# A change to a kernel

A Trainium2 kernel in raw Bass. Each change is traced through the code before it is run; then its result is given, and at the end why.

## The inputs

From the reference program:

~~~python
kernel_name = 'mk_cond_resid_d2_seqx_r8_66e575'
~~~

The reference program's inputs, by name, type and shape:

~~~text
x: float32 [8, 128, 512]
itok_B_0_15: int32 [8]
itok_Bx16_0_63: int32 [8, 16]
itok_B_207_1644: int32 [8]
L0_cond_weight: float32 [16, 512, 512]
L1_cond_Wq: float32 [4096, 512]
L1_cond_Wk: float32 [1024, 512]
L1_cond_Wv: float32 [1024, 512]
L1_cond_Wo: float32 [512, 4096]
L1_cond_q_norm_w: float32 [128]
L1_cond_k_norm_w: float32 [128]
L1_cond_k_cache: float32 [64, 32, 8, 128]
L1_cond_v_cache: float32 [64, 32, 8, 128]
~~~

## The kernel

This version passes the check below. Parts that the changes do not touch are left out, as marked.

~~~python
from contextlib import ExitStack
import numpy as np
import concourse.bass as bass
from concourse import mybir
F32 = mybir.dt.float32
F32R = mybir.dt.float32r
BF16 = mybir.dt.bfloat16
F16 = mybir.dt.float16
I32 = mybir.dt.int32
ALU = mybir.AluOpType
ACT = mybir.ActivationFunctionType
P = 128
NB = 8
NK = 8
G = 4
HID = 512
D = 128
NT = 4
NPG = 16
PSZ = 32
KEYS = 640
NU = NB * NK
EPS = 1e-6
WC = 512
NWC = 10
NWS = 13
NWR = 3
N_WARM = 44
MAGIC = 12582912.0
MASKED = 1e30
TWO_PI_1 = 6.28125
TWO_PI_2 = 0.0019350051879882812
TWO_PI_3 = 3.0199159819567027e-07
HALF_PI = 1.5707963267948966
PI_IN = 3.1415925
ANG_SIN, ANG_COS = 7, 9
ROPE_DVE = 13
ROOT_D = float(np.sqrt(D))
T_BANK = (0, 1, 0, 0, 1)
NA = 12
PS = 4096.0
RING = 6
COPY_SP = (1, 1, 1, 1, 1, 1, 2, 2, 2, 2, 2, 2, 1, 1, 1, 1)
COPY_ACT = (1, 1, 1, 1, 1, 1, 1, 1, 1, 1, 0, 0, 0, 0, 0, 0)
NGRP = NPG // 4
HI_ACT = {(0, 6): (1, 0), (0, 7): (1, 1), (0, 8): (1, 1), (0, 9): (2, 0),
          (1, 0): (-5, 0), (1, 1): (-4, 0), (1, 2): (-4, 1),
          0: (-6, 0), 1: (-5, 0), 2: (-4, 0), 3: (-2, 0), 4: (-2, 1), 5: (-2, 0),
          6: (-1, 0), 7: (0, 0), 8: (0, 1), 9: (1, 1)}
LO_DVE = {(0, 6): (1, 1), (0, 7): (1, 1), (0, 9): (2, 1),
          5: (-2, 1), 7: (0, 1)}
LO_POOL = {(0, 8): (1, 1), (1, 0): (-5, 1), (1, 1): (-4, 1), (1, 2): (-3, 0),
           0: (-6, 1), 1: (-5, 1), 2: (-4, 1), 3: (-2, 1), 4: (-1, 0), 6: (-1, 1),
           8: (1, 0), 9: (2, 0)}
LOAD_AT = {(1, 0): -6, (1, 1): -6, (1, 2): -5, (1, 3): -4, (1, 4): -3, (1, 5): -3,
           0: -7, 1: -6, 2: -5, 3: -5, 4: -4, 5: -3, 6: -2, 7: -1, 8: -1, 9: 0}
BESIDE = (3, 4, 5, 9)
RAW_PLACE = {0: 0, 1: 1, 2: 2, 6: 0, 7: 1, 8: 2}
RAW_BEFORE = {6: 0, 7: 1, 8: 2, 10: 7, 11: 8, 12: 6}
def at_period(table, period, slot=None):
    found = []
    for hk in range(NK):
        for c in range(NWC):
            if hk == 0 and not (0, c) in table or not ((hk, c) in table or c in table):
                continue
            at = table[(hk, c)] if (hk, c) in table else table[c]
            if at == (period - NB * hk if slot is None else (period - NB * hk, slot)):
                found.append((hk, c))
    return found
def copies_of(period, act=False):
    if not 0 <= period < len(COPY_SP):
        return []
    first = sum(COPY_SP[:period]) + sum(COPY_ACT[:period]) + (COPY_SP[period] if act else 0)
    return [((NA + k // NGRP) % NB, k % NGRP)
            for k in range(first, first + (COPY_ACT if act else COPY_SP)[period])]
def copied_from(b):
    return 2 * (NA // NB + (b < NA % NB))
def build(nc, x, xt, lw, wall, kv, ids_lens, table, pages, qkw, consts, iota, out):
    with ExitStack() as ctx:
        def sb(name, shape, dt=F32):
            return ctx.enter_context(nc.sbuf_tensor(name, shape, dt))
        def pb(name, shape, dt=F32):
            return ctx.enter_context(nc.psum_tensor(name, shape, dt))
        def sem(name):
            return ctx.enter_context(nc.semaphore(name))
        def slots(name, n):
            return [sem(f"{name}{i}") for i in range(n)]
        xh = sb("xh", [P, 4, NB * P], F32R)
        xl = sb("xl", [P, 4, NB * P], F32R)
# ... lines 90 to 92 left out
        wraw = sb("wraw", [P, NWR, WC])
        first = sb("first", [P, 5 * HID])
        tab = sb("tab", [P, NB, 4, D])
        mask = sb("mask", [P, 2, KEYS], BF16)
        iot = sb("iot", [NB, NT * P], F16)
        lenc = sb("lenc", [NB, 1], I32)
        lencf = sb("lencf", [NB, 1])
        raw = sb("raw", [P, 4 * HID + 256])
# ... lines 101 to 107 left out
        kl = sb("kl", [P, 2, KEYS], F32R)
        vh = sb("vh", [P, 2, NT, D], F32R)
        vl = sb("vl", [P, 2, NT, D], F32R)
        vnh = sb("vnh", [P, 3, D], F32R)
        vnl = sb("vnl", [P, 3, D], F32R)
# ... lines 113 to 127 left out
        rc = sb("rc", [P, 2, G])
        il = sb("il", [P, 2 * NB], I32)
        tabb = sb("tabb", [P, NB * NT], I32)
        page = sb("page", [1, NB * NPG + NB], I32)
        cst = sb("cst", [P, 3 + 64])
        rowsb = cst[:, 0:3]
        ilf = sb("ilf", [P, 2 * NB])
        lenf = ilf[:, NB:2 * NB]
        posf = sb("posf", [P, NB])
        tabf = sb("tabf", [P, NB * NT])
        kidx = sb("kidx", [P, NA * NT], I32)
        inv_s = cst[:, 3:67]
        side = turned[:, :, :].rearrange("p t n -> p (t n)").bitcast(F32)
        w_beside = (side[:, 0:WC], pr[:, 2, 0:WC], pr[:, 3, 0:WC], side[:, WC:2 * WC])
        qkw_s = acc[:, NB - 4, 0:2 * D]
        qw_s, kw_s = qkw_s[:, 0:D], qkw_s[:, D:2 * D]
        ang = pr[:, 0, 0:512].rearrange("p (b f) -> p b f", b=NB)
        rnd = pr[:, 1, 0:512].rearrange("p (b f) -> p b f", b=NB)
        sn = acc[:, NB - 2, :].rearrange("p (b f) -> p b f", b=NB)
        cs = acc[:, NB - 3, :].rearrange("p (b f) -> p b f", b=NB)
        xts = first[:, 0:HID].rearrange("p (t n) -> p t n", t=4)
        lws = first[:, HID:5 * HID].rearrange("p (t n) -> p t n", t=4)
        upper = pr[:, G:2 * G, :].rearrange("p g k -> p (g k)")
        lws1 = upper[:, 0:2048].rearrange("p (t n) -> p t n", t=4)
        xts1 = upper[:, 2048:2560].rearrange("p (t n) -> p t n", t=4)
        rawk = [raw[:, 2 * HID * n:2 * HID * n + HID] for n in range(2)]
        rawv = [raw[:, 2 * HID * n + HID:2 * HID * (n + 1)].rearrange("p (t d) -> p t d", t=NT)
                for n in range(2)]
        upper16 = raw[:, 2 * HID:2 * HID + G * KEYS // 2].bitcast(F16).rearrange(
            "p (g k) -> p g k", g=G)
        def plane(a):
            return a.bitcast(F16).rearrange("p (t n) -> p t n", t=5)
        ring_rest = pr[:, RING:2 * G, :].rearrange("p g k -> p (g k)")
        planes = ((plane(first[:, 0:5 * HID // 2]), plane(first[:, 5 * HID // 2:5 * HID])),
                  (plane(ring_rest), turned[:, :, :]))
        S = pb("S", [P, 2, 512])
        T = pb("T", [P, 2, 512])
        O = pb("O", [P, 512])
        Q = pb("Q", [P, 512])
        KV = pb("KV", [P, 512])
        Y = pb("Y", [P, 512])
        d_ids, d_small, d_tab, d_page, d_iota = (sem("d_ids"), sem("d_small"), sem("d_tab"),
                                                 sem("d_page"), sem("d_iota"))
        d_w, d_xt, d_x, d_rawk, d_rawv = (slots("d_w", NWC), slots("d_xt", 2), slots("d_x", 2),
                                          slots("d_rawk", 2), slots("d_rawv", 2))
        d_lw = [slots("d_lwa", 4), slots("d_lwb", 4)]
        d_out = sem("d_out")
        d_copy = slots("d_copy", NB)
        d_k, d_v, d_lenc, d_rows, d_mask = (sem("d_k"), sem("d_v"), sem("d_lenc"), sem("d_rows"),
                                            slots("d_mask", 2))
        d_t1 = [slots("d_t1a", G), slots("d_t1b", G)]
        d_t2 = [slots("d_t2a", G), slots("d_t2b", G)]
        c_id0, c_ident, c_mhalf, c_mask_new = (sem("c_id0"), sem("c_ident"), sem("c_mhalf"),
                                               sem("c_mask_new"))
        c_ilf, c_tabf, c_kidx, c_pos, c_ang, c_sin, c_cos = (
            sem("c_ilf"), sem("c_tabf"), sem("c_kidx"), sem("c_pos"), sem("c_ang"), sem("c_sin"),
            sem("c_cos"))
        c_rope, c_ropep, c_ropew, c_lenc, c_rows = (sem("c_rope"), sem("c_ropep"), sem("c_ropew"),
                                                    sem("c_lenc"), sem("c_rows"))
        l_mm, l_add, l_t, l_hi, l_lo = (sem("l_mm"), sem("l_add"), sem("l_t"), sem("l_hi"),
                                        sem("l_lo"))
        w_hi, w_lo = slots("w_hi", NWC), slots("w_lo", NWC)
        p_q, p_kv, p_qt, p_kt, p_s, p_t, p_pv, p_y = (
            sem("p_q"), sem("p_kv"), sem("p_qt"), sem("p_kt"), sem("p_s"), sem("p_t"), sem("p_pv"),
            sem("p_y"))
        a_sqk, a_vn, a_sqq, a_exp, a_kc, a_kn, a_q, a_p, a_o = (
            sem("a_sqk"), sem("a_vn"), sem("a_sqq"), sem("a_exp"), sem("a_kc"), sem("a_kn"),
            sem("a_q"), sem("a_p"), sem("a_o"))
        v_max, v_rc, v_qm1, v_qm2, v_km, v_vn, v_kadd = (
            sem("v_max"), sem("v_rc"), sem("v_qm1"), sem("v_qm2"), sem("v_km"), sem("v_vn"),
            sem("v_kadd"))
        v_kn, v_q, v_p, v_o, v_y = sem("v_kn"), sem("v_q"), sem("v_p"), sem("v_o"), sem("v_y")
        g_vhi, g_vlo, g_kc, g_qadd, g_var, g_rst, g_norm = (
            sem("g_vhi"), sem("g_vlo"), sem("g_kc"), sem("g_qadd"), sem("g_var"), sem("g_rst"),
            sem("g_norm"))
        v_sm, a_f1, v_f2, g_pl = sem("v_sm"), sem("a_f1"), sem("v_f2"), sem("g_pl")
        copy = nc.dram_tensor("cache_rows", (2 * NK, NB, NPG, PSZ * D), F32, kind="Internal").ap()
        mask_rows = nc.dram_tensor("mask_rows", (NB, NT * P), BF16, kind="Internal").ap()
# ... lines 206 to 208 left out
        def bc(src, n):
            return src.unsqueeze(0).broadcast_to([P, n])
        def slot(u, g):
            return (u % 2) * G + g if u < NA else (G * (u - NA) + g) % RING
        def lower16(u, g):
            return pr[:, slot(u, g), 0:KEYS // 2].bitcast(F16)
        def raw_at(u):
            return u % 2 if u < NA else 0
        def taken(u):
            return 16 * ((u - NA) // 2 + 1)
        def l0_in(b):
            return (xts1, lws1) if b == 1 else (xts, lws)
        def l0_bank(b):
            return Y[:, :] if b <= 3 else KV[:, :]
        def w_cols(hk, c):
            n = (NWC * hk + c) % NWS
            return slice(n * WC, (n + 1) * WC)
        def w_raw(hk, c):
            if hk == 0 and c in BESIDE:
                return w_beside[BESIDE.index(c)]
            n = NWC * hk + c
            return wraw[:, RAW_PLACE.get(n, n % NWR), :]
        def x_cols(b):
            return slice(b * P, (b + 1) * P)
        def halves(a):
            return a.rearrange("p (h f) -> p h f", h=2)
        block = ctx.enter_context(nc.Block())
        @block.sync
        def _(e):
            def load_x(b):
                if b >= 2:
                    e.wait_ge(l_mm, b if b > 2 else 1)
                xs, ws = l0_in(b)
                e.dma_start(xs, xt[b]).then_inc(d_xt[b % 2], 16)
                if b == 0:
                    e.wait_ge(d_page, 16)
                e.load(id_reg, page[0:1, NB * NPG + b:NB * NPG + b + 1])
                number = e.snap(id_reg, min_val=0, max_val=15)
                for t in range(4):
                    e.dma_start(ws[:, t, :],
                                lw[bass.ds(number, 1), t * P:(t + 1) * P, :].rearrange(
                                    "a p n -> (a p) n")).then_inc(d_lw[b % 2][t], 16)
                if NB - 4 <= b < NB - 1:
                    e.wait_ge(c_rope, ROPE_DVE)
                    e.wait_ge(c_ropep, 3)
                if b >= 2:
                    e.wait_ge(l_add, b - 1)
                e.dma_start(acc[:, b, :], x[b]).then_inc(d_x[b % 2], 16)
            def load_w(hk, c):
                n = NWC * hk + c
                if n >= NWR and not (hk == 0 and c in BESIDE):
                    old, oc = divmod(RAW_BEFORE.get(n, n - NWR), NWC)
                    e.wait_ge(w_lo[oc], old + 1)
                e.dma_start(w_raw(hk, c), wall[hk, :, c * WC:(c + 1) * WC]).then_inc(d_w[c], 16)
            def load_kt(v, t):
                if v >= 2 and t == 0:
                    e.wait_ge(g_kc, v - 1)
                hk, b = divmod(v, NB)
                first_page = NPG * b + 4 * t
                e.load(kt_regs, page[0:1, first_page:first_page + 4])
                numbers = [e.snap(r, min_val=0, max_val=63) for r in kt_regs]
                for j in range(4):
                    k = 4 * t + j
                    e.dma_start(
                        rawk[v % 2][:, k * PSZ:(k + 1) * PSZ],
                        kv[2 * hk + 1, bass.ds(numbers[j], 1), :].rearrange("a (p n) -> (a p) n", p=P)
                    ).then_inc(d_rawk[v % 2], 16)
            def copy_pages(b, t):
                first_page = NPG * b + 4 * t
                e.load(kt_regs, page[0:1, first_page:first_page + 4])
                numbers = [e.snap(r, min_val=0, max_val=63) for r in kt_regs]
                for j in range(4):
                    e.dma_start(
                        copy[copied_from(b):2 * NK, b, 4 * t + j, :],
                        kv[copied_from(b):2 * NK, bass.ds(numbers[j], 1), :].rearrange(
                            "r a n -> (r a) n")
                    ).then_inc(d_copy[b], 16)
            def load_k(v):
                hk, b = divmod(v, NB)
                if v < NA + NB:
                    e.wait_ge(d_copy[b], 16 * NPG)
                e.wait_ge(g_kc, NA - 1 if v == NA else v)
                e.dma_start(rawk[0].rearrange("d (k r) -> d k r", r=PSZ),
                            copy[2 * hk + 1, b].rearrange("k (d r) -> d k r", r=PSZ)).then_inc(d_k, 16)
            def load_v(v):
                hk, b = divmod(v, NB)
                if v < NA + NB:
                    e.wait_ge(d_copy[b], 16 * NPG)
                e.wait_ge(g_vlo, NA - 1 if v == NA else v)
                e.dma_start(rawv[0], copy[2 * hk, b].rearrange("k (r d) -> (k r) d", d=D).rearrange(
                    "(t p) d -> p t d", p=P)).then_inc(d_v, 16)
            def turn_upper(u, g):
                if g == 0:
                    if u == NA:
                        e.wait_ge(l_mm, NB)
                    elif u == NA + 1:
                        e.wait_ge(p_t, 5 * NA)
                    else:
                        e.wait_ge(a_p, 5 * (u - 2) + 5)
                e.wait_ge(a_f1, G * (u - NA) + g + 1)
                e.dma_start_transpose(planes[u % 2][0][:, :, g * P:(g + 1) * P], upper16[:, g, :]
                                      ).then_inc(d_t1[u % 2][g], 16)
            def turn_lower(u, g):
                if g == 0:
                    if u == NA:
                        e.wait_ge(l_mm, NB)
                    elif u >= NA + 2:
                        e.wait_ge(g_pl, 5 * (u - 2 - NA) + 5)
                e.wait_ge(v_f2, G * (u - NA) + g + 1)
                e.dma_start_transpose(planes[u % 2][1][:, :, g * P:(g + 1) * P], lower16(u, g)
                                      ).then_inc(d_t2[u % 2][g], 16)
            def store(w):
                e.wait_ge(v_y, w + 1)
                e.dma_start(out[w % NB], acc[:, w % NB, :]).then_inc(d_out, 16)
            def next_weights(i):
                for hk, c in at_period(LOAD_AT, i):
                    load_w(hk, c)
            def load_mask(u):
                if u >= 2:
                    e.wait_ge(v_max, 4 * (u - 1))
                e.dma_start(mask[:, u % 2, 0:NT * P], bc(mask_rows[u % NB], NT * P)
                            ).then_inc(d_mask[u % 2], 16)
            e.dma_start(il[:, :], bc(ids_lens, 2 * NB)).then_inc(d_ids, 16)
            e.dma_start(lenc[:, :], ids_lens[NB:2 * NB].unsqueeze(1)).then_inc(d_lenc, 16)
            load_x(0)
            for t in range(NT):
                load_kt(0, t)
            load_w(0, 5)
            e.wait_ge(c_rows, 1)
            e.dma_start(mask_rows, mask[0:NB, 1, 0:NT * P]).then_inc(d_rows, 16)
            load_x(1)
            e.wait_ge(d_rows, 16)
            load_mask(0)
            load_mask(1)
            for t in range(NT):
                load_kt(1, t)
            load_x(2)
            for c in range(6, NWC):
                load_w(0, c)
            for i in range(0, NA):
                if i + 1 >= 2:
                    load_mask(i + 1)
                if i + 2 < NA:
                    for t in range(NT):
                        load_kt(i + 2, t)
                if i + 3 < NB:
                    load_x(i + 3)
                if i + 2 >= NA:
                    load_k(i + 2)
                next_weights(i)
                for b, t in copies_of(i):
                    copy_pages(b, t)
            for i in range(NA, NU + 2):
                if NA <= i - 1 < NU:
                    for g in (2, 3):
                        turn_upper(i - 1, g)
                        turn_lower(i - 1, g)
                if i + 1 < NU:
                    load_mask(i + 1)
                if i + 2 < NU:
                    load_k(i + 2)
                for b, t in copies_of(i):
                    copy_pages(b, t)
                if i < NU:
                    for g in (0, 1):
                        turn_upper(i, g)
                        turn_lower(i, g)
                    load_v(i)
                    next_weights(i)
                if i - 3 >= NU - NB:
                    store(i - 3)
            store(NU - 1)
            e.wait_ge(d_out, 16 * NB)
        @block.gpsimd
        def _(e):
            def gather_v(v, t):
                if t == 0:
                    e.wait_ge(c_kidx, 2)
                    if v >= 2:
                        e.wait_ge(g_vlo, v - 1)
                e.indirect_dma_start(
                    out=rawv[v % 2][:, t, :], out_offset=None,
                    in_=kv.rearrange("c a (r d) -> (c a r) d", d=D),
                    in_offset=bass.IndirectOffsetOnAxis(
                        ap=kidx[:, NT * v + t:NT * v + t + 1], axis=0)
                ).then_inc(d_rawv[v % 2], 16)
            def minus(dst, src, hi):
                return e.tensor_tensor(dst, src, hi.bitcast(F32), ALU.subtract)
            def split_w(period, place):
                for hk, c in at_period(LO_POOL, period, place):
                    e.wait_ge(w_hi[c], hk + 1)
                    minus(wl[:, w_cols(hk, c)], w_raw(hk, c), wh[:, w_cols(hk, c)]
                          ).then_inc(w_lo[c], 1)
            def norm(u, g):
                e.wait_ge(v_rc, 2 * u + (2 if g == 3 else 1))
                e.tensor_scalar(pr[:, slot(u, g), :], pr[:, slot(u, g), :], rc[:, u % 2, g:g + 1],
                                1.0, ALU.mult, ALU.mult).then_inc(g_norm, 1)
            def p_lo(u, t):
                i = 5 * u + t
                if t == 0:
                    for g in range(G):
                        e.wait_ge(d_t2[u % 2][g], taken(u))
                e.wait_ge(p_pv, i - 2)
                if u == NA and t < 3:
                    e.wait_ge(v_p, 5 * NA)
                e.tensor_scalar(ptl[:, i % 3, :], planes[u % 2][1][:, t, :], 1.0 / PS, 1.0,
                                ALU.mult, ALU.mult).then_inc(g_pl, 1)
            def values_hi(u):
                if u < NA:
                    e.wait_ge(d_rawv[u % 2], 64 * (u // 2 + 1))
                else:
                    e.wait_ge(d_v, 16 * (u - NA + 1))
                if u >= 2:
                    e.wait_ge(p_pv, 5 * (u - 1))
                e.tensor_scalar(vh[:, u % 2, :, :], rawv[raw_at(u)], 1.0, 1.0, ALU.mult, ALU.mult
                                ).then_inc(g_vhi, 1)
            def values_lo(u):
                e.wait_ge(g_vhi, u + 1)
                minus(vl[:, u % 2, :, :], rawv[raw_at(u)], vh[:, u % 2, :, :]).then_inc(g_vlo, 1)
            def keys_lo(j):
                e.wait_ge(a_kc, j + 1)
                if j >= 2:
                    e.wait_ge(p_s, 4 * (j - 1))
                minus(kl[:, j % 2, 0:512], rawk[raw_at(j)], kh[:, j % 2, 0:512]).then_inc(g_kc, 1)
            def q_sum(j):
                e.wait_ge(v_qm2, j + 1)
                e.tensor_tensor(m1[:, :, :], m1[:, :, :], m2[:, :, :], ALU.add).then_inc(g_qadd, 1)
            def scales(j):
                s = slice(0, G + 1)
                e.wait_ge(a_sqk, j + 1)
                e.wait_ge(a_sqq, j + 1)
                e.tensor_scalar(var[:, j % 2, s], ssq[:, j % 2, s], 1.0, D * EPS, ALU.mult, ALU.add
                                ).then_inc(g_var, 1)
                e.wait_ge(g_var, j + 1)
                e.tensor_tensor(rst[:, j % 2, s], var[:, j % 2, s], mhalf[:, s], ALU.pow
                                ).then_inc(g_rst, 1)
            def rope_part(n, part):
                src = sn if part < 2 else cs
                wt, scale = ((qw_s, -1.0), (kw_s, ROOT_D))[n]
                half = slice(64 * (part % 2), 64 * (part % 2) + 64)
                dst = tab[:, 2:NB, 2 * n + (part < 2), half]
                wv = wt[:, half].unsqueeze(1).broadcast_to([P, NB - 2, 64])
                e.wait_ge(c_sin if part < 2 else c_cos, 1)
                e.wait_ge(d_small, 16)
                e.tensor_tensor(dst, src[:, 2:NB, :], wv, ALU.mult).then_inc(c_ropew, 1)
                e.wait_ge(c_ropew, {0: 1, 2: 2, 3: 3}[part])
                e.tensor_scalar(dst, dst, -scale if part == 1 else scale, 1.0, ALU.mult,
                                ALU.mult).then_inc(c_ropep, 1)
            e.memset(ident[:, :], 0.0).then_inc(c_id0, 1)
            e.wait_ge(c_id0, 1)
            e.affine_select(out=ident[:, :], in_=ident[:, :], compare_op=ALU.not_equal, fill=1.0,
                            base=0, pattern=[[-1, P]], channel_multiplier=1).then_inc(c_ident, 1)
            e.memset(mhalf[:, :], -0.5).then_inc(c_mhalf, 1)
            e.memset(mask[:, :, NT * P:KEYS], 0.0).then_inc(c_mask_new, 1)
            e.wait_ge(c_mhalf, 1)
            for i in range(-1, NA + 1):
                j = i + 1
                if 0 <= i < NA:
                    values_hi(i)
                    values_lo(i)
                if 0 < j < NA:
                    gather_v(j, 0)
                    gather_v(j, 1)
                keys_lo(j)
                split_w(i, 0)
                q_sum(j)
                scales(j)
                if i < 0:
                    gather_v(0, 0)
                    gather_v(0, 1)
                if j < NA:
                    gather_v(j, 2)
                    gather_v(j, 3)
                if 0 <= i < NA:
                    for g in range(3):
                        norm(i, g)
                split_w(i, 1)
                if i == -1:
                    rope_part(0, 0)
                    rope_part(0, 2)
                    rope_part(0, 3)
                if 0 <= i < NA:
                    norm(i, 3)
            for i in range(NA + 1, NU + 1):
                j, w = i + 1, i - 1
                nxt = j < NU
                split_w(i, 0)
                if nxt:
# ... lines 497 to 508 left out
        def _(e):
            def rounded(dst, src):
                return e.activation(dst, src, ACT.Copy)
            def split_chunk(hk, c):
                e.wait_ge(d_w[c], 16 * (hk + 1))
                n = NWC * hk + c - NWS
                if n >= 0:
                    old, oc = divmod(n, NWC)
                    u = NB * old + NB - 1
                    if oc < 4:
# ... lines 519 to 523 left out
                rounded(wh[:, w_cols(hk, c)], w_raw(hk, c)).then_inc(w_hi[c], 1)
            def split_w(period, place):
                for hk, c in at_period(HI_ACT, period, place):
                    split_chunk(hk, c)
            def l0_hi(b):
                e.wait_ge(l_t, b + 1)
                rounded(xh[:, :, x_cols(b)], Q[:, :].rearrange("p (t n) -> p t n", t=4)
                        ).then_inc(l_hi, 1)
# ... lines 532 to 542 left out
                else:
                    e.activation(pth[:, i % 3, :], planes[u % 2][0][:, t, :], ACT.Copy,
                                 scale=1.0 / PS).then_inc(a_p, 1)
            def output_hi(o):
                e.wait_ge(p_pv, 5 * o + 5)
                if o >= 1:
                    e.wait_ge(p_y, 4 * o)
                rounded(oh[:, :], O[:, :]).then_inc(a_o, 1)
            def keys_hi(j):
                if j < NA:
                    e.wait_ge(d_rawk[j % 2], 256 * (j // 2 + 1))
                else:
                    e.wait_ge(d_k, 16 * (j - NA + 1))
                if j >= 2:
                    e.wait_ge(p_s, 4 * (j - 1))
                rounded(kh[:, j % 2, 0:512], rawk[raw_at(j)]).then_inc(a_kc, 1)
            def q_squares(j):
                e.wait_ge(v_qm2, j + 1)
                for r in range(G):
                    part = Q[:, r * D:(r + 1) * D]
                    made = e.activation(part, part, ACT.Square, accum_out=ssq[:, j % 2, r:r + 1])
                made.then_inc(a_sqq, 1)
            def k_squares(j):
                e.wait_ge(p_kv, j + 1)
                e.activation(KV[:, 384:512], KV[:, 0:128], ACT.Square,
                             accum_out=ssq[:, j % 2, 4:5]).then_inc(a_sqk, 1)
            def new_v_hi(j):
                if j >= 3:
                    e.wait_ge(p_pv, 5 * (j - 2))
                rounded(vnh[:, j % 3, :], KV[:, 128:256]).then_inc(a_vn, 1)
            def copied_pages(period):
                if period == 0:
                    e.wait_ge(d_page, 16)
                pages_of = []
                for b, t in copies_of(period, act=True):
                    first_page = NPG * b + 4 * t
                    e.load(copy_regs, page[0:1, first_page:first_page + 4])
                    numbers = [e.snap(r, min_val=0, max_val=63) for r in copy_regs]
                    pages_of += [(b, 4 * t + j, numbers[j]) for j in range(4)]
                return pages_of
            def copy_page(b, k, number):
                e.dma_start(copy[copied_from(b):2 * NK, b, k, :],
                            kv[copied_from(b):2 * NK, bass.ds(number, 1), :].rearrange(
                                "r a n -> (r a) n")).then_inc(d_copy[b], 16)
            def upper_plane(u, g):
                n = u - NA
                e.wait_ge(v_rc, 2 * NA + G * n + g + 1)
                if n == 0:
                    e.wait_ge(g_kc, NA)
                    e.wait_ge(g_vlo, NA)
                else:
                    e.wait_ge(d_t1[(u - 1) % 2][g], taken(u - 1))
                    e.wait_ge(v_f2, G * (n - 1) + g + 1)
                e.activation(upper16[:, g, :], pr[:, slot(u, g), :], ACT.Copy,
                             scale=rc[:, u % 2, g:g + 1]).then_inc(a_f1, 1)
            def q_hi(j):
                e.wait_ge(p_qt, j + 1)
                if j >= 2:
                    e.wait_ge(p_s, 4 * (j - 1))
                rounded(qh[:, j % 2, :], T[:, 1, :]).then_inc(a_q, 1)
            def new_k_hi(j):
                e.wait_ge(p_kt, j + 1)
                rounded(kh[:, j % 2, 512:640], KV[:, 256:384]).then_inc(a_kn, 1)
            def exp(u, g):
                e.wait_ge(v_max, 4 * u + g + 1)
                e.activation(pr[:, slot(u, g), :], pr[:, slot(u, g), :], ACT.Exp,
                             bias=nb[:, u % 2, g:g + 1], scale=-1.0,
                             accum_out=sm[:, u % 2, g:g + 1]).then_inc(a_exp, 1)
# ... lines 611 to 616 left out
            for g in range(4):
                e.dma_start(tabb[32 * g:32 * g + 32, :],
                            table[g:g + 1, :].broadcast_to([32, NB * NT])).then_inc(d_tab, 16)
            e.wait_ge(c_mhalf, 1)
            e.activation(warmed[:, :], mhalf[:, :], ACT.Sin)
# ... lines 622 to 724 left out
        def _(e):
            def minus(dst, src, hi):
                return e.tensor_tensor(dst, src, hi.bitcast(F32), ALU.subtract)
            def split_chunk(hk, c):
                e.wait_ge(w_hi[c], hk + 1)
                minus(wl[:, w_cols(hk, c)], w_raw(hk, c), wh[:, w_cols(hk, c)]
                      ).then_inc(w_lo[c], 1)
            def split_w(period, place):
                for hk, c in at_period(LO_DVE, period, place):
                    split_chunk(hk, c)
            def rope_part(n, part, rest):
                src = sn if part < 2 else cs
                wt, scale = ((qw_s, -1.0), (kw_s, ROOT_D))[n]
                half = slice(64 * (part % 2), 64 * (part % 2) + 64)
                bs = slice(2, NB) if rest else slice(0, 2)
                e.wait_ge(c_sin if part < 2 else c_cos, 1)
                e.wait_ge(d_small, 16)
                e.scalar_tensor_tensor(
                    out=tab[:, bs, 2 * n + (part < 2), half], in0=src[:, bs, :],
                    scalar=-scale if part == 1 else scale,
                    in1=wt[:, half].unsqueeze(1).broadcast_to([P, NB - 2 if rest else 2, 64]),
                    op0=ALU.mult, op1=ALU.mult).then_inc(c_rope, 1)
            def l0_add(b):
                e.wait_ge(l_mm, b + 1)
                e.wait_ge(d_x[b % 2], 16 * (b // 2 + 1))
                e.tensor_tensor(acc[:, b, :], acc[:, b, :], l0_bank(b), ALU.add
                                ).then_inc(l_add, 1)
            def l0_lo(b):
                e.wait_ge(l_hi, b + 1)
                minus(xl[:, :, x_cols(b)], Q[:, :].rearrange("p (t n) -> p t n", t=4),
                      xh[:, :, x_cols(b)]).then_inc(l_lo, 1)
            def key_rows():
                e.wait_ge(d_tab, 64)
                e.tensor_copy(tabf[:, :], tabb[:, :]).then_inc(c_tabf, 1)
                e.wait_ge(c_tabf, 1)
                e.tensor_scalar(kidx[:, 0:NB * NT], tabf[:, :], 32.0, rowsb[:, 1:2], ALU.mult,
                                ALU.add).then_inc(c_kidx, 1)
                e.wait_ge(c_kidx, 1)
                e.tensor_scalar(kidx[:, NB * NT:NA * NT], kidx[:, 0:(NA - NB) * NT], 4096.0, None,
                                ALU.add).then_inc(c_kidx, 1)
            def largest(u, g):
                if g == 0:
                    if u == 0:
                        e.wait_ge(c_mask_new, 1)
                    e.wait_ge(d_mask[u % 2], 16 * (u // 2 + 1))
                    e.wait_ge(g_rst, u + 1)
                h = G * (u - NA) + g - RING
                if h >= 0:
                    e.wait_ge(d_t2[h // G % 2][h % G], taken(NA + h // G))
                elif u > NA:
                    e.wait_ge(p_t, 5 * NA)
                elif u >= 2 and g == 0:
                    e.wait_ge(p_t, 5 * (u - 1))
                elif u == 1 and g == 0:
                    e.wait_ge(l_mm, 2)
                elif g == 0:
                    e.wait_ge(c_cos, 1)
                e.wait_ge(p_s, 4 * u + g + 1)
                e.tensor_tensor_reduce(
                    pr[:, slot(u, g), :].rearrange("p (a n) -> p a n", a=2), S[:, :, 0:320],
                    mask[:, u % 2, :].rearrange("p (a n) -> p a n", a=2), rst[:, u % 2, g:g + 1], 3e38,
                    ALU.add, ALU.min, nb[:, u % 2, g:g + 1]).then_inc(v_max, 1)
            def recip(u, gs):
                e.wait_ge(a_exp, 4 * u + gs.stop)
                e.reciprocal(rc[:, u % 2, gs], sm[:, u % 2, gs]).then_inc(v_rc, 1)
            def scaled_recip(u, g):
                e.wait_ge(a_exp, 4 * u + g + 1)
                e.tensor_scalar(sm[:, u % 2, g:g + 1], sm[:, u % 2, g:g + 1], 1.0 / PS, None,
                                ALU.mult).then_inc(v_sm, 1)
                e.wait_ge(v_sm, G * (u - NA) + g + 1)
                e.reciprocal(rc[:, u % 2, g:g + 1], sm[:, u % 2, g:g + 1]).then_inc(v_rc, 1)
            def lower_plane(u, g):
                e.wait_ge(a_f1, G * (u - NA) + g + 1)
                e.scalar_tensor_tensor(
                    out=lower16(u, g), in0=pr[:, slot(u, g), :], scalar=rc[:, u % 2, g:g + 1],
                    in1=upper16[:, g, :], op0=ALU.mult, op1=ALU.subtract).then_inc(v_f2, 1)
            def p_lo(u, t):
                i = 5 * u + t
                e.wait_ge(a_p, i + 1)
                minus(ptl[:, i % 3, :], T[:, T_BANK[t], :], pth[:, i % 3, :]).then_inc(v_p, 1)
            def q_part(v, which):
                return tab[:, v % NB, which, :].unsqueeze(1).broadcast_to([P, G, D])
            def output_lo(o):
                e.wait_ge(a_o, o + 1)
                minus(ol[:, :], O[:, :], oh[:, :]).then_inc(v_o, 1)
            def q_products(j):
# ... lines 811 to 817 left out
                e.tensor_tensor(m1[:, :, :], Q[:, :].rearrange("p (r d) -> p r d", r=G),
                                q_part(j, 0), ALU.mult).then_inc(v_qm1, 1)
                if j >= 1:
                    e.wait_ge(g_qadd, j)
# ... lines 822 to 825 left out
            def k_products(j):
                e.wait_ge(a_vn, j + 1)
                if j >= 1:
                    e.wait_ge(p_kt, j)
                if j == 0:
                    e.wait_ge(c_rope, 8)
                e.tensor_tensor(k1[:, :], KV[:, 0:128], tab[:, j % NB, 2, :], ALU.mult)
                e.tensor_tensor(halves(k2[:, :])[:, ::-1, :], halves(KV[:, 0:128]),
                                halves(tab[:, j % NB, 3, :]), ALU.mult).then_inc(v_km, 1)
            def new_v_lo(j):
                e.wait_ge(a_vn, j + 1)
                if j >= 3:
                    e.wait_ge(p_pv, 5 * (j - 2))
                minus(vnl[:, j % 3, :], KV[:, 128:256], vnh[:, j % 3, :]).then_inc(v_vn, 1)
            def k_sum(j):
                e.wait_ge(g_rst, j + 1)
                e.wait_ge(v_km, j + 1)
                e.tensor_tensor_reduce(k1[:, :], k1[:, :], k2[:, :], rst[:, j % 2, 4:5], 3e38,
                                       ALU.add, ALU.min, kmin[:, :]).then_inc(v_kadd, 1)
            def q_lo(j):
                e.wait_ge(a_q, j + 1)
                minus(ql[:, j % 2, :], T[:, 1, :], qh[:, j % 2, :]).then_inc(v_q, 1)
            def new_k_lo(j):
                e.wait_ge(a_kn, j + 1)
                minus(kl[:, j % 2, 512:640], KV[:, 256:384], kh[:, j % 2, 512:640]
                      ).then_inc(v_kn, 1)
            def add_output(o):
                e.wait_ge(p_y, 4 * o + 4)
                if o < NB:
                    e.wait_ge(l_t, o + 1)
                e.tensor_tensor(acc[:, o % NB, :], acc[:, o % NB, :], Y[:, :], ALU.add
                                ).then_inc(v_y, 1)
            e.wait_ge(d_lenc, 16)
            e.tensor_copy(lencf[:, :], lenc[:, :]).then_inc(c_lenc, 1)
            e.wait_ge(c_lenc, 1)
            e.wait_ge(d_iota, 16)
            e.tensor_scalar(mask[0:NB, 1, 0:NT * P], iot[:, :], lencf[:, 0:1], MASKED, ALU.is_ge,
                            ALU.mult).then_inc(c_rows, 1)
            e.wait_ge(d_ids, 32)
            e.tensor_copy(ilf[:, :], il[:, :]).then_inc(c_ilf, 1)
            e.wait_ge(c_ilf, 1)
            e.tensor_scalar(posf[:, :], lenf, rowsb[:, 0:1], None, ALU.add).then_inc(c_pos, 1)
            e.wait_ge(c_pos, 1)
            for b in range(NB):
# ... lines 870 to 874 left out
            e.wait_ge(c_ang, 2)
            e.tensor_scalar(rnd, rnd, -MAGIC, None, ALU.add).then_inc(c_ang, 1)
            for i, c in enumerate((TWO_PI_1, TWO_PI_2, TWO_PI_3)):
                e.wait_ge(c_ang, 3 + i)
                e.scalar_tensor_tensor(out=ang, in0=rnd, scalar=-c, in1=ang, op0=ALU.mult,
                                       op1=ALU.add).then_inc(c_ang, 1)
            e.wait_ge(c_ang, 6)
            e.tensor_scalar(ang, ang, PI_IN, -PI_IN, ALU.min, ALU.max).then_inc(c_ang, 1)
# ... lines 883 to 885 left out
            e.wait_ge(c_ang, 8)
            e.tensor_scalar(rnd, rnd, -1.0, HALF_PI, ALU.mult, ALU.add).then_inc(c_ang, 1)
            split_chunk(0, 0)
            split_chunk(0, 1)
# ... lines 890 to 997 left out
        def _(e):
            def three(dst, lh, ll, rh, rl, first, last):
                e.matmul(dst, lh, rh, start=first, stop=False)
                e.matmul(dst, lh, rl, start=False, stop=False)
                return e.matmul(dst, ll, rh, start=False, stop=last)
            def four_turned(dst, tiles):
                for i, tile in enumerate(tiles):
                    made = e.transpose(dst[:, i * P:(i + 1) * P], tile, ident[:, :])
                return made
            def l0_part(b, t):
                xs, ws = l0_in(b)
                if t == 0:
                    e.wait_ge(d_xt[b % 2], 16 * (b // 2 + 1))
                    if b >= 4:
                        e.wait_ge(v_vn, b)
                    elif b >= 1:
                        e.wait_ge(l_add, b)
                e.wait_ge(d_lw[b % 2][t], 16 * (b // 2 + 1))
                made = e.matmul(l0_bank(b), xs[:, t, :], ws[:, t, :], start=(t == 0), stop=(t == 3))
                if t == 3:
                    made.then_inc(l_mm, 1)
            def l0_product(b):
                for t in range(4):
                    l0_part(b, t)
            def l0_turn(b):
                e.wait_ge(l_add, b + 1)
                if b >= 1:
                    e.wait_ge(a_sqq, b)
                four_turned(Q[:, :], [acc[:, b, t * P:(t + 1) * P] for t in range(4)]
                            ).then_inc(l_t, 1)
            def project_q(v):
                hk, b = divmod(v, NB)
                if v < NB:
                    e.wait_ge(l_hi, b + 1)
                    e.wait_ge(l_lo, b + 1)
                if v >= 1:
                    e.wait_ge(a_sqq, v)
                for t in range(4):
                    if b == 0:
                        e.wait_ge(w_lo[t], hk + 1)
                    three(Q[:, :], xh[:, t, x_cols(b)], xl[:, t, x_cols(b)], wh[:, w_cols(hk, t)],
                          wl[:, w_cols(hk, t)], t == 0, t == 3).then_inc(p_q, 1)
# ... lines 1040 to 1052 left out
            def scores(u, g):
                qs = slice(g * P, (g + 1) * P)
                def part(l, r, first, last):
                    for a in range(2):
                        made = e.matmul(S[:, a, 0:320], l[:, u % 2, qs],
                                        r[:, u % 2, 320 * a:320 * a + 320], start=first, stop=last)
                    return made
# ... lines 1060 to 1065 left out
                if g == 0:
                    e.wait_ge(g_kc, u + 1)
                    e.wait_ge(v_kn, u + 1)
                part(qh, kl, False, False)
# ... lines 1070 to 1072 left out
            def turn_p(u, t):
                if t == 0:
                    e.wait_ge(g_norm, 4 * u + 4)
                if t < 2 and u >= 1:
                    e.wait_ge(v_p, 5 * (u - 1) + 4 + t)
                elif t in (2, 3):
                    e.wait_ge(v_p, 5 * u + t if t == 3 else 5 * u + 1)
                elif t == 4:
                    e.wait_ge(v_q, u + 3)
                four_turned(T[:, T_BANK[t], :], [pr[:, slot(u, g), t * P:(t + 1) * P]
                                                 for g in range(G)]).then_inc(p_t, 1)
            def times_v(u, t):
                i = 5 * u + t
                if t == 0:
                    e.wait_ge(g_vlo, u + 1)
                    e.wait_ge(v_vn, u + 1)
                    if u >= 1:
# ... lines 1090 to 1112 left out
            def turn_q(v):
                e.wait_ge(g_qadd, v + 1)
                if v > NA + 1:
                    e.wait_ge(v_q, v)
                    if v == NA + 2:
                        e.wait_ge(v_p, 5 * NA)
                elif v >= 2:
                    e.wait_ge(v_p, 5 * (v - 2) + 2)
                four_turned(T[:, 1, :], [m1[:, r, :] for r in range(G)]).then_inc(p_qt, 1)
            def turn_k(v):
                e.wait_ge(v_kadd, v + 1)
                if 3 <= v < NB - 1:
                    e.wait_ge(l_add, v + 2)
                e.transpose(KV[:, 256:384], k1[:, :], ident[:, :]).then_inc(p_kt, 1)
# ... lines 1127 to 1211 left out
def kernel(x, itok_B_0_15, itok_Bx16_0_63, itok_B_207_1644, L0_cond_weight, L1_cond_Wq, L1_cond_Wk,
# ... lines 1213 to 1219 left out
    def by_head(w, n):
        return w.reshape(NK, n, 4, P).transpose(0, 3, 2, 1)
# ... lines 1222 to 1250 left out
    for name, a in arrays.items():
        ins[f"in_{name}"] = a
        args.append(nc.dram_tensor(f"in_{name}", a.shape, mybir.dt.from_np(a.dtype),
                                   kind="ExternalInput").ap())
    o = nc.dram_tensor("out_0", (NB, P, HID), F32, kind="ExternalOutput").ap()
# ... lines 1256 to 1259 left out
~~~

## The check

Each version is built for the chip and then run in the instruction-level simulator with its race detector on. The run must end, and the outputs must be finite and agree with the reference within bounds. A version can fail by a data race, a semaphore race, a deadlock, NaN or inf, wrong values, a read of memory that it has not written, or a refusal by the build. The simulator fills memory that was never written with NaN and refuses most reads of bytes that still belong to an earlier tile.

## Change 1, to the kernel above

~~~diff
--- before.py
+++ after.py
@@ -37,17 +37,18 @@
 ROPE_DVE = 13
 ROOT_D = float(np.sqrt(D))
 T_BANK = (0, 1, 0, 0, 1)
+NL = NB
 NA = 12
 PS = 4096.0
 RING = 6
-COPY_SP = (1, 1, 1, 1, 1, 1, 2, 2, 2, 2, 2, 2, 1, 1, 1, 1)
-COPY_ACT = (1, 1, 1, 1, 1, 1, 1, 1, 1, 1, 0, 0, 0, 0, 0, 0)
+COPY_SP = (1, 1, 1, 1, 1, 1, 2, 2, 3, 3, 3, 3, 2)
+COPY_ACT = (1, 1, 1, 1, 1, 1, 1, 1, 0, 0, 0, 0, 0)
 NGRP = NPG // 4
 HI_ACT = {(0, 6): (1, 0), (0, 7): (1, 1), (0, 8): (1, 1), (0, 9): (2, 0),
           (1, 0): (-5, 0), (1, 1): (-4, 0), (1, 2): (-4, 1),
           0: (-6, 0), 1: (-5, 0), 2: (-4, 0), 3: (-2, 0), 4: (-2, 1), 5: (-2, 0),
           6: (-1, 0), 7: (0, 0), 8: (0, 1), 9: (1, 1)}
-LO_DVE = {(0, 6): (1, 1), (0, 7): (1, 1), (0, 9): (2, 1),
+LO_DVE = {(0, 6): (1, 1), (0, 7): (1, 1), (0, 9): (2, 1), (1, 4): (-1, 0),
           5: (-2, 1), 7: (0, 1)}
 LO_POOL = {(0, 8): (1, 1), (1, 0): (-5, 1), (1, 1): (-4, 1), (1, 2): (-3, 0),
            0: (-6, 1), 1: (-5, 1), 2: (-4, 1), 3: (-2, 1), 4: (-1, 0), 6: (-1, 1),
@@ -61,7 +62,8 @@
     found = []
     for hk in range(NK):
         for c in range(NWC):
-            if hk == 0 and not (0, c) in table or not ((hk, c) in table or c in table):
+            own = hk == 0 or (table is LO_POOL and (hk, c) in LO_DVE)
+            if not ((hk, c) in table or (c in table and not own)):
                 continue
             at = table[(hk, c)] if (hk, c) in table else table[c]
             if at == (period - NB * hk if slot is None else (period - NB * hk, slot)):
@@ -71,10 +73,7 @@
     if not 0 <= period < len(COPY_SP):
         return []
     first = sum(COPY_SP[:period]) + sum(COPY_ACT[:period]) + (COPY_SP[period] if act else 0)
-    return [((NA + k // NGRP) % NB, k % NGRP)
-            for k in range(first, first + (COPY_ACT if act else COPY_SP)[period])]
-def copied_from(b):
-    return 2 * (NA // NB + (b < NA % NB))
+    return [divmod(k, NGRP) for k in range(first, first + (COPY_ACT if act else COPY_SP)[period])]
 def build(nc, x, xt, lw, wall, kv, ids_lens, table, pages, qkw, consts, iota, out):
     with ExitStack() as ctx:
         def sb(name, shape, dt=F32):
@@ -135,7 +134,7 @@
         lenf = ilf[:, NB:2 * NB]
         posf = sb("posf", [P, NB])
         tabf = sb("tabf", [P, NB * NT])
-        kidx = sb("kidx", [P, NA * NT], I32)
+        kidx = sb("kidx", [P, NB * NT], I32)
         inv_s = cst[:, 3:67]
         side = turned[:, :, :].rearrange("p t n -> p (t n)").bitcast(F32)
         w_beside = (side[:, 0:WC], pr[:, 2, 0:WC], pr[:, 3, 0:WC], side[:, WC:2 * WC])
@@ -173,8 +172,8 @@
         d_lw = [slots("d_lwa", 4), slots("d_lwb", 4)]
         d_out = sem("d_out")
         d_copy = slots("d_copy", NB)
-        d_k, d_v, d_lenc, d_rows, d_mask = (sem("d_k"), sem("d_v"), sem("d_lenc"), sem("d_rows"),
-                                            slots("d_mask", 2))
+        d_k, d_v, d_mask, d_lenc, d_rows = (slots("d_k", 2), slots("d_v", 2), slots("d_mask", 2),
+                                            sem("d_lenc"), sem("d_rows"))
         d_t1 = [slots("d_t1a", G), slots("d_t1b", G)]
         d_t2 = [slots("d_t2a", G), slots("d_t2b", G)]
         c_id0, c_ident, c_mhalf, c_mask_new = (sem("c_id0"), sem("c_ident"), sem("c_mhalf"),
@@ -263,15 +262,14 @@
             def load_kt(v, t):
                 if v >= 2 and t == 0:
                     e.wait_ge(g_kc, v - 1)
-                hk, b = divmod(v, NB)
-                first_page = NPG * b + 4 * t
+                first_page = NPG * v + 4 * t
                 e.load(kt_regs, page[0:1, first_page:first_page + 4])
                 numbers = [e.snap(r, min_val=0, max_val=63) for r in kt_regs]
                 for j in range(4):
                     k = 4 * t + j
                     e.dma_start(
                         rawk[v % 2][:, k * PSZ:(k + 1) * PSZ],
-                        kv[2 * hk + 1, bass.ds(numbers[j], 1), :].rearrange("a (p n) -> (a p) n", p=P)
+                        kv[1, bass.ds(numbers[j], 1), :].rearrange("a (p n) -> (a p) n", p=P)
                     ).then_inc(d_rawk[v % 2], 16)
             def copy_pages(b, t):
                 first_page = NPG * b + 4 * t
@@ -279,24 +277,25 @@
                 numbers = [e.snap(r, min_val=0, max_val=63) for r in kt_regs]
                 for j in range(4):
                     e.dma_start(
-                        copy[copied_from(b):2 * NK, b, 4 * t + j, :],
-                        kv[copied_from(b):2 * NK, bass.ds(numbers[j], 1), :].rearrange(
-                            "r a n -> (r a) n")
+                        copy[:, b, 4 * t + j, :],
+                        kv[:, bass.ds(numbers[j], 1), :].rearrange("r a n -> (r a) n")
                     ).then_inc(d_copy[b], 16)
             def load_k(v):
                 hk, b = divmod(v, NB)
-                if v < NA + NB:
+                if v < NL + NB:
                     e.wait_ge(d_copy[b], 16 * NPG)
-                e.wait_ge(g_kc, NA - 1 if v == NA else v)
-                e.dma_start(rawk[0].rearrange("d (k r) -> d k r", r=PSZ),
-                            copy[2 * hk + 1, b].rearrange("k (d r) -> d k r", r=PSZ)).then_inc(d_k, 16)
+                e.wait_ge(g_kc, v - 1 if v <= NA else v)
+                e.dma_start(rawk[raw_at(v)].rearrange("d (k r) -> d k r", r=PSZ),
+                            copy[2 * hk + 1, b].rearrange("k (d r) -> d k r", r=PSZ)
+                            ).then_inc(d_k[v % 2], 16)
             def load_v(v):
                 hk, b = divmod(v, NB)
-                if v < NA + NB:
+                if v < NL + NB:
                     e.wait_ge(d_copy[b], 16 * NPG)
-                e.wait_ge(g_vlo, NA - 1 if v == NA else v)
-                e.dma_start(rawv[0], copy[2 * hk, b].rearrange("k (r d) -> (k r) d", d=D).rearrange(
-                    "(t p) d -> p t d", p=P)).then_inc(d_v, 16)
+                e.wait_ge(g_vlo, v - 1 if v <= NA else v)
+                e.dma_start(rawv[raw_at(v)], copy[2 * hk, b].rearrange(
+                    "k (r d) -> (k r) d", d=D).rearrange("(t p) d -> p t d", p=P)
+                            ).then_inc(d_v[v % 2], 16)
             def turn_upper(u, g):
                 if g == 0:
                     if u == NA:
@@ -348,33 +347,37 @@
             for i in range(0, NA):
                 if i + 1 >= 2:
                     load_mask(i + 1)
-                if i + 2 < NA:
+                if i + 2 < NL:
                     for t in range(NT):
                         load_kt(i + 2, t)
+                else:
+                    load_k(i + 2)
                 if i + 3 < NB:
                     load_x(i + 3)
-                if i + 2 >= NA:
+                next_weights(i)
+                if NL <= i + 2 < NA:
+                    load_v(i + 2)
+                for b, t in copies_of(i):
+                    copy_pages(b, t)
+            for i in range(NA, NU + 2):
+                if NA <= i - 1 < NU:
+                    turn_upper(i - 1, 2)
+                    turn_upper(i - 1, 3)
+                    turn_lower(i - 1, 2)
+                    turn_lower(i - 1, 3)
+                if i + 1 < NU:
+                    load_mask(i + 1)
+                if i + 2 < NU:
                     load_k(i + 2)
                 next_weights(i)
                 for b, t in copies_of(i):
                     copy_pages(b, t)
-            for i in range(NA, NU + 2):
-                if NA <= i - 1 < NU:
-                    for g in (2, 3):
-                        turn_upper(i - 1, g)
-                        turn_lower(i - 1, g)
-                if i + 1 < NU:
-                    load_mask(i + 1)
-                if i + 2 < NU:
-                    load_k(i + 2)
-                for b, t in copies_of(i):
-                    copy_pages(b, t)
                 if i < NU:
-                    for g in (0, 1):
-                        turn_upper(i, g)
-                        turn_lower(i, g)
+                    turn_upper(i, 0)
                     load_v(i)
-                    next_weights(i)
+                    turn_lower(i, 0)
+                    turn_upper(i, 1)
+                    turn_lower(i, 1)
                 if i - 3 >= NU - NB:
                     store(i - 3)
             store(NU - 1)
@@ -383,7 +386,7 @@
         def _(e):
             def gather_v(v, t):
                 if t == 0:
-                    e.wait_ge(c_kidx, 2)
+                    e.wait_ge(c_kidx, 1)
                     if v >= 2:
                         e.wait_ge(g_vlo, v - 1)
                 e.indirect_dma_start(
@@ -414,10 +417,10 @@
                 e.tensor_scalar(ptl[:, i % 3, :], planes[u % 2][1][:, t, :], 1.0 / PS, 1.0,
                                 ALU.mult, ALU.mult).then_inc(g_pl, 1)
             def values_hi(u):
-                if u < NA:
+                if u < NL:
                     e.wait_ge(d_rawv[u % 2], 64 * (u // 2 + 1))
                 else:
-                    e.wait_ge(d_v, 16 * (u - NA + 1))
+                    e.wait_ge(d_v[u % 2], 16 * ((u - NL) // 2 + 1))
                 if u >= 2:
                     e.wait_ge(p_pv, 5 * (u - 1))
                 e.tensor_scalar(vh[:, u % 2, :, :], rawv[raw_at(u)], 1.0, 1.0, ALU.mult, ALU.mult
@@ -466,7 +469,7 @@
                 if 0 <= i < NA:
                     values_hi(i)
                     values_lo(i)
-                if 0 < j < NA:
+                if 0 < j < NL:
                     gather_v(j, 0)
                     gather_v(j, 1)
                 keys_lo(j)
@@ -476,7 +479,7 @@
                 if i < 0:
                     gather_v(0, 0)
                     gather_v(0, 1)
-                if j < NA:
+                if j < NL:
                     gather_v(j, 2)
                     gather_v(j, 3)
                 if 0 <= i < NA:
@@ -549,10 +552,10 @@
                     e.wait_ge(p_y, 4 * o)
                 rounded(oh[:, :], O[:, :]).then_inc(a_o, 1)
             def keys_hi(j):
-                if j < NA:
+                if j < NL:
                     e.wait_ge(d_rawk[j % 2], 256 * (j // 2 + 1))
                 else:
-                    e.wait_ge(d_k, 16 * (j - NA + 1))
+                    e.wait_ge(d_k[j % 2], 16 * ((j - NL) // 2 + 1))
                 if j >= 2:
                     e.wait_ge(p_s, 4 * (j - 1))
                 rounded(kh[:, j % 2, 0:512], rawk[raw_at(j)]).then_inc(a_kc, 1)
@@ -581,9 +584,9 @@
                     pages_of += [(b, 4 * t + j, numbers[j]) for j in range(4)]
                 return pages_of
             def copy_page(b, k, number):
-                e.dma_start(copy[copied_from(b):2 * NK, b, k, :],
-                            kv[copied_from(b):2 * NK, bass.ds(number, 1), :].rearrange(
-                                "r a n -> (r a) n")).then_inc(d_copy[b], 16)
+                e.dma_start(copy[:, b, k, :],
+                            kv[:, bass.ds(number, 1), :].rearrange("r a n -> (r a) n")
+                            ).then_inc(d_copy[b], 16)
             def upper_plane(u, g):
                 n = u - NA
                 e.wait_ge(v_rc, 2 * NA + G * n + g + 1)
@@ -757,11 +760,8 @@
                 e.wait_ge(d_tab, 64)
                 e.tensor_copy(tabf[:, :], tabb[:, :]).then_inc(c_tabf, 1)
                 e.wait_ge(c_tabf, 1)
-                e.tensor_scalar(kidx[:, 0:NB * NT], tabf[:, :], 32.0, rowsb[:, 1:2], ALU.mult,
-                                ALU.add).then_inc(c_kidx, 1)
-                e.wait_ge(c_kidx, 1)
-                e.tensor_scalar(kidx[:, NB * NT:NA * NT], kidx[:, 0:(NA - NB) * NT], 4096.0, None,
-                                ALU.add).then_inc(c_kidx, 1)
+                e.tensor_scalar(kidx[:, :], tabf[:, :], 32.0, rowsb[:, 1:2], ALU.mult, ALU.add
+                                ).then_inc(c_kidx, 1)
             def largest(u, g):
                 if g == 0:
                     if u == 0:
~~~

### Trace

1. Hunks in order.
   - Constants: `NL = 8` is added, `COPY_SP` and `COPY_ACT` are rewritten, and `LO_DVE` gains `(1, 4): (-1, 0)`.
   - `at_period` gets an `own` rule. `copies_of` returns `divmod(k, NGRP)`, and `copied_from` goes away.
   - `kidx` shrinks to 32 columns. `d_k` and `d_v` become pairs of semaphores.
   - `load_kt` reads `kv[1]`. The copies move all 16 rows.
   - `load_k`/`load_v` get parity slots and new waits on `g_kc`/`g_vlo`.
   - SP loops: units 8..11 come through `load_k`/`load_v`. `next_weights`, `load_v` and the turns are reordered for i >= 12.
   - Pool: `c_kidx` wait 1, gathers for v < 8, `values_hi` on `d_v[u % 2]`.
   - ACT: `keys_hi` on `d_k[j % 2]`; `copy_page` over all rows.
   - DVE: `key_rows` loses the second `kidx` part.

2. Copy tables. `COPY_SP` sums to 6+4+12+2 = 24 and `COPY_ACT` to 8, so 32 = NB * NGRP groups. Unit order is b = k // 4. Periods hold k: 0: 0,1; 1: 2,3; 2: 4,5; 3: 6,7; 4: 8,9; 5: 10,11; 6: 12-14; 7: 15-17; 8: 18-20; 9: 21-23; 10: 24-26; 11: 27-29; 12: 30,31. Each (b, page) is written once, and `d_copy[b]` ends at 16*16 = 256, the value awaited.

3. Could SP wait for a copy it has yet to issue? `load_k(v)` runs at i = v-2.
   - v=8 at i=6 needs k 0..3 (periods 0,1). v=11 at i=9 needs 12..15 (6,7). v=12 at i=10 needs 16..19 (7,8).
   - v=14 at i=12 runs before `copies_of(12)` and needs 24..27 (10,11).
   - v=15 at i=13 needs 28..31 (11,12), and `copies_of(12)` is called in the second loop.

   ACT's last share is k=17 in period 7. From v=16 on, SP has already waited for every `d_copy[b]` in its own program. That closes it; the ACT call sites are left out, but they served periods up to 9 before.

4. Shapes. `copy[:, b, 4 * t + j, :]` is (16, 4096), and `kv[:, ds, :]` regrouped is (16, 4096). The first 8 units have hk = 0, so `kv[1]` is the key row and `NPG * v` the page offset. Gather indices use columns 4v..4v+3, at most 31 of 32. The removed `+4096` part served hk = 1 only. `c_kidx` now ends at 1, which is what `gather_v` waits for. No mismatch.

5. Reuse of `rawk`. `load_k` waits `v - 1 if v <= NA else v`.
   - v=8 into rawk[0]: last reader unit 6, whose `keys_lo` makes g_kc 7 = v-1.
   - v=11 into rawk[1]: unit 9 makes 10 = v-1. v=12 into rawk[0]: unit 10 makes 11.
   - v=13 into rawk[0]: unit 12 makes 13 = v.

   `keys_lo` waits `a_kc`, so the ACT read is covered too. `load_v` has the same numbers with `g_vlo`: 7 for v=8, 11 for v=12, 13 for v=13. Both halves are safe.

6. Does `upper16` trample rawk[1] or rawv[1] of unit 11? `upper16` starts at column 1024 of `raw`, inside slot 1. `upper_plane(12, g)` waits `g_kc` 12 and `g_vlo` 12, which are `keys_lo(11)` and `values_lo(11)`. Those lines close it.

7. Semaphore counts. `d_k[j % 2]` is awaited at 16*((j-8)//2+1): j=8: 16, j=9: 16 on the other, j=10: 32. `load_k(10)` waits g_kc 9, after `keys_lo(8)`, so 16 on d_k[0] was already consumed. From v=13 the loads are serial. `d_v` behaves alike: `load_v(10)` waits g_vlo 9. The Trainium skill's DMA page warns that two transfers in flight on one semaphore can satisfy a wait early; here no second one is in flight.

8. First SP loop, new `load_v(8)` at i=6: it waits g_vlo 7 from `values_lo(6)`, in Pool period 6. That needs `p_pv` 25 and the gather of unit 6, neither later on SP. Before it `next_weights(6)` loads (1,6), which waits for (1,3) at Pool period 6 place 1. Pool reaches that after `norm(6, 2)`, with mask 6 loaded at i=5. Pool needs `load_v(8)` only in its period 8. At i=7, `load_v(9)` waits g_vlo 8 in Pool period 7, whose `keys_lo(8)` uses `load_k(8)`, issued. No cycle.

9. Second SP loop: `next_weights(i)` now precedes `turn_upper(i, 0)` and `load_v(i)`. The tight case is chunk 6 at -2, which waits for chunk 3 at Pool (-2, 1), the same period. Could Pool stand before place 1 on `load_v(i)`? Pool's first loop does values up to unit 11, and the steady loop starts at 13 with w = i-1, so unit 12 can be taken only from period 13. The values therefore appear to lag one period and use `load_v(i-1)`; the exact lines are left out. `p_lo(w)` needs the turns of unit i-1, issued at the top of period i. `largest(i, 3)` has h = 4n-3, group 1 of unit i-1. Nothing printed closes a loop.

10. Turn order: `turn_upper(u, 3)` now precedes `turn_lower(u, 2)`. Does `a_f1` for group 3 need `d_t2[u % 2][2]`? `upper_plane(u, 3)` waits `d_t1` and `v_f2` of unit u-1 and its own `v_rc`. The first `largest` to need `turn_lower(u, 2)` is (u+2, 0). So no. `load_v(i)` between the turns waits g_vlo i, from values of unit i-1, which need no turn of unit i. All transposes stay on SP's queue, one stream, the case the Trainium skill's DMA page allows.

11. `LO_DVE (1, 4): (-1, 0)`. `own` is true for `LO_POOL` at (1,4), and (1,4) is not in that table, so Pool drops it. For hk 0 the new condition still demands (0, c). DVE does it in period 7, place 0. Counts: `w_lo[4]` must reach 2 for `load_w(1, 7)` (n=17, waiting n=14). The `split_chunk` wait is w_hi[4] >= 2, from ACT period 6 place 1. Pool's (2,4) increment comes after a load that SP issues after that wait, so increments stay ordered. wl slot 14 % 13 = 1 follows the ACT write of the same wh slot, whose reader waits are in ACT's partly left-out `split_chunk`.

12. Every other `LO_DVE` entry has place 1. Does DVE call `split_w(i, 0)`? The DVE period loop is left out. `split_w` there takes a place argument, but that does not prove the call. If it were absent, `w_lo[4]` would stay at 1 and SP would hang in period 7 at `load_w(1, 7)`. This remains open.

13. Weighing: the addresses, counts and order of the moved loads agree at every trip traced. The riskiest new access is `load_v(8)` into rawv[0], closed by `e.wait_ge(g_vlo, v - 1 if v <= NA else v)`. The one open threat is a hang from place 0 on DVE, in unprinted lines. No printed line yields a failure, so a pass is expected, with a hang as the alternative.

Verdict before the run: it passes the check (chance of passing: 79 in 100).

### Result

The version passed the check.

## Why change 1 passed

A near version failed with a semaphore race:

~~~text
SemaphoreRace: SP (I-1744) increments semaphore 140:d_k from 16 to 32 and is not ordered after Activation (I-6242)'s wait for it >= 16, which can be met by SP (I-1676) (incremented it to 16) and also by this update: on hardware the wait may pass after either.
~~~

From that version to this one:

~~~diff
--- before.py
+++ after.py
@@ -173,6 +173,6 @@
         d_out = sem("d_out")
         d_copy = slots("d_copy", NB)
-        d_k, d_v, d_lenc, d_rows, d_mask = (sem("d_k"), sem("d_v"), sem("d_lenc"), sem("d_rows"),
-                                            slots("d_mask", 2))
+        d_k, d_v, d_mask, d_lenc, d_rows = (slots("d_k", 2), slots("d_v", 2), slots("d_mask", 2),
+                                            sem("d_lenc"), sem("d_rows"))
         d_t1 = [slots("d_t1a", G), slots("d_t1b", G)]
         d_t2 = [slots("d_t2a", G), slots("d_t2b", G)]
@@ -288,5 +288,5 @@
                 e.dma_start(rawk[raw_at(v)].rearrange("d (k r) -> d k r", r=PSZ),
                             copy[2 * hk + 1, b].rearrange("k (d r) -> d k r", r=PSZ)
-                            ).then_inc(d_k, 16)
+                            ).then_inc(d_k[v % 2], 16)
             def load_v(v):
                 hk, b = divmod(v, NB)
@@ -296,5 +296,5 @@
                 e.dma_start(rawv[raw_at(v)], copy[2 * hk, b].rearrange(
                     "k (r d) -> (k r) d", d=D).rearrange("(t p) d -> p t d", p=P)
-                            ).then_inc(d_v, 16)
+                            ).then_inc(d_v[v % 2], 16)
             def turn_upper(u, g):
                 if g == 0:
@@ -421,5 +421,5 @@
                     e.wait_ge(d_rawv[u % 2], 64 * (u // 2 + 1))
                 else:
-                    e.wait_ge(d_v, 16 * (u - NL + 1))
+                    e.wait_ge(d_v[u % 2], 16 * ((u - NL) // 2 + 1))
                 if u >= 2:
                     e.wait_ge(p_pv, 5 * (u - 1))
@@ -556,5 +556,5 @@
                     e.wait_ge(d_rawk[j % 2], 256 * (j // 2 + 1))
                 else:
-                    e.wait_ge(d_k, 16 * (j - NL + 1))
+                    e.wait_ge(d_k[j % 2], 16 * ((j - NL) // 2 + 1))
                 if j >= 2:
                     e.wait_ge(p_s, 4 * (j - 1))
~~~

The riskiest place is the load of units 8 to 12, where two key loads can now be in flight. `load_k(v)` waits `e.wait_ge(g_kc, v - 1 if v <= NA else v)`, so the load of unit 9 waits for `g_kc` 8, which `keys_lo(7)` gives. Nothing there waits for `keys_hi(8)` to have passed its own wait.

With a single `d_k`, `keys_hi(8)` waits for 16 while the load of unit 9 may raise it from 16 to 32. The message says exactly this: SP's increment "from 16 to 32" is not ordered after Activation's wait for `>= 16`. It names instructions by id, not units; `load_k` on SP begins at unit 8, so the step to 16 is the load of unit 8 and the step from 16 to 32 that of unit 9.

The passing version uses `.then_inc(d_k[v % 2], 16)` and `16 * ((j - NL) // 2 + 1)`. On one parity the next load is unit 10. It waits for `g_kc` 9, made by `keys_lo(8)`, which waits `a_kc` 9, after `keys_hi(8)` passed its wait. `d_v` changes likewise.

The deciding rule is in the message; the DMA page supports it: one semaphore per in-flight slot, since another DMA's early engine completions can fill the count.

On a chip. No chip run of this version is shown, and a pass in the simulator leaves that open.

The trace in hindsight. The forecast was right. Step 7 decided it: "`load_k(10)` waits g_kc 9, after `keys_lo(8)`", which orders each same-parity increment after the earlier wait; from unit 13 the wait is `v` and the loads are serial. One detail of step 10 is false: for i = 12, `load_v(i)` waits for `g_vlo` 11 (`v - 1`), not 12, as step 5 has it; its conclusion stands. Steps 3, 9, 11 and 12 rest partly on left-out lines: the ACT call sites, the steady Pool loop, the `wh` waits in ACT's `split_chunk`, and the DVE period loop. The pass settles the open doubt of step 12, since `w_lo[4]` short by one would have hung SP at `load_w(1, 7)`, and the hang considered in step 9.

To carry over. When a slot count rises from one to two and loads are allowed to run one unit further ahead, check that each semaphore's next increment is ordered after the wait for the previous value or after the increments which that wait counted; otherwise give each in-flight slot its own semaphore.
